# A change to a kernel

A Trainium2 kernel in raw Bass. Each change is traced through the code before it is run; then its result is given, and at the end why.

## The inputs

From the reference program:

~~~python
kernel_name = 'mk_hybrid_d2_jaxref_r8_2f08df'
~~~

The reference program's inputs, by name, type and shape:

~~~text
L0_attn_a_hidden_states: float32 [1, 1024, 256]
L0_attn_a_Wq: float32 [256, 256]
L0_attn_a_bq: float32 [256]
L0_attn_a_Wk: float32 [256, 256]
L0_attn_a_bk: float32 [256]
L0_attn_a_Wv: float32 [256, 256]
L0_attn_a_bv: float32 [256]
L0_attn_a_Wo: float32 [256, 256]
L0_attn_a_bo: float32 [256]
L0_attn_a_truth_gate: float32 [1]
L0_attn_a_balance_gate: float32 [1]
L0_attn_a_order_gate: float32 [1]
L0_attn_a_justice_gate: float32 [1]
L0_attn_a_harmony_gate: float32 [1]
L0_attn_b_Wq: float32 [256, 192]
L0_attn_b_Wk: float32 [256, 192]
L0_attn_b_Wv: float32 [256, 384]
L0_attn_b_Wa: float32 [256, 6]
L0_attn_b_Wb: float32 [256, 6]
L0_attn_b_Wg: float32 [256, 384]
L0_attn_b_Wo: float32 [384, 256]
L0_attn_b_conv_wq: float32 [192, 4]
L0_attn_b_conv_wk: float32 [192, 4]
L0_attn_b_conv_wv: float32 [384, 4]
L0_attn_b_A_log: float32 [6]
L0_attn_b_dt_bias: float32 [6]
L0_attn_b_norm_weight: float32 [64]
L0_ffn_W_up: float32 [1024, 256]
L0_ffn_W_gate: float32 [1024, 256]
L0_ffn_W_down: float32 [256, 1024]
L1_attn_a_key: float32 [2, 256, 256]
L1_attn_a_value: float32 [2, 256, 256]
L1_attn_a_Wqkv: float32 [768, 256]
L1_attn_a_Wproj: float32 [256, 256]
L1_attn_a_bproj: float32 [256]
L1_attn_b_Wqd: float32 [256, 64]
L1_attn_b_Wqu: float32 [64, 256]
L1_attn_b_Wqr: float32 [64, 1024]
L1_attn_b_Wkvd: float32 [256, 64]
L1_attn_b_Wku: float32 [64, 256]
L1_attn_b_Wvu: float32 [64, 256]
L1_attn_b_Wkr: float32 [256, 64]
L1_attn_b_Wo: float32 [256, 256]
L1_ffn_gate_w: float32 [8, 256]
L1_ffn_w_up: float32 [704, 256]
L1_ffn_w_gate: float32 [704, 256]
L1_ffn_w_down: float32 [256, 704]
L1_ffn_up_A: float32 [8, 16, 256]
L1_ffn_up_B: float32 [8, 704, 16]
L1_ffn_gate_A: float32 [8, 16, 256]
L1_ffn_gate_B: float32 [8, 704, 16]
L1_ffn_down_A: float32 [8, 16, 704]
L1_ffn_down_B: float32 [8, 256, 16]
~~~

## The kernel

This version passes the check below. Parts that the changes do not touch are left out, as marked.

~~~python
from contextlib import ExitStack
import numpy as np
import concourse.bass as bass
from concourse import mybir
F32 = mybir.dt.float32
BF16 = mybir.dt.bfloat16
U32 = mybir.dt.uint32
ALU = mybir.AluOpType
ACT = mybir.ActivationFunctionType
AX = mybir.AxisListType
P = 128
S = 1024
D = 256
NT = S // P
KT = D // P
HALF = 512
NH2 = S // HALF
HEADS = 16
HD = D // HEADS
# ... lines 20 to 26 left out
        self.ident = self.sb("identity", [P, P], F32)
        self.ones = self.sb("ones_row", [1, P], F32)
        self.ones_sq = self.sb("ones_square", [P, P], F32)
# ... lines 30 to 37 left out
        self.psum = self.ps("psum", [P, 8, HALF], F32)
# ... lines 39 to 43 left out
    def sem(self, name):
        self.n += 1
        self.sems.append(self.nc.alloc_semaphore(f"{name}_{self.n}"))
        return self.sems[-1]
# ... lines 48 to 55 left out
class Norm:
    PAIRS, BEHIND = NT // 2, 3
    def __init__(self, core, tag, scope, room=None):
        self.core, sem = core, lambda n: core.sem(f"{tag}_next_{n}")
# ... lines 60 to 65 left out
        core = self.core
# ... lines 67 to 76 left out
        core, two = self.core, slice(2 * p, 2 * p + 2)
# ... lines 78 to 85 left out
    def act(self, act):
        core = self.core
# ... lines 88 to 91 left out
        for p in range(self.PAIRS):
# ... lines 93 to 96 left out
            act.activation(self.xn[:, 2 * p, :], core.X[:, 2 * p, :], ACT.Identity, bias=core.shift[:, 2 * p:2 * p + 1],
                           scale=core.rstd[:, 2 * p:2 * p + 1]).then_inc(self.xn_even, 1)
# ... lines 99 to 116 left out
def load_inputs(nc, core, x_dram, loads):
    X, ident = core.X, core.ident
    zeroed, made = core.sem("ident_zeroed"), core.sem("consts_made")
# ... lines 120 to 164 left out
def ternary_weights(nc, core, scope, w, loaded):
    scale = core.sb("ternary_scales", [P, 3], F32, scope)
# ... lines 167 to 169 left out
    flat = [ups[:].rearrange("p k n -> p (k n)"), gates[:].rearrange("p k n -> p (k n)"),
# ... lines 171 to 205 left out
def ternary_ffn(nc, core, tag, weights, loads):
    scale, ups, gates, downs = weights
    X, XNT, psum = core.X, core.XNT, core.psum
    sem = lambda n: core.sem(tag + n)
# ... lines 210 to 212 left out
    with ExitStack() as tmp:
# ... lines 214 to 220 left out
        cols = lambda half: slice(half * HALF, (half + 1) * HALF)
        units = [(e, half) for half in range(NH2) for e in range(NE)]
        with nc.Block() as block:
# ... lines 224 to 252 left out
            def _(act):
# ... lines 254 to 259 left out
                for u in range(len(units) + 2):
                    if u < len(units):
# ... lines 262 to 264 left out
                        act.activation(sil[:, u % 2, :], psum[:, 2 * (u % 2), :], ACT.Silu,
                                       scale=scale[:, 0:1]).then_inc(act_done, 1)
# ... lines 267 to 317 left out
def attention_heads(nc, core, tag, causal, V, O, q_max, k_max, keys, queries, shift_row, exp_kw,
                    shift_dt, mask=None, head_loads=None, prep=None, rope=None):
    psum, ident = core.psum, core.ident
    sem = lambda n: core.sem(f"{tag}_{n}")
# ... lines 322 to 588 left out
def attention16(nc, core, tag, early, wv_d, wo_d, biases, gates, pos_d, next_loads):
    X, XNT, psum, ident = core.X, core.XNT, core.psum, core.ident
    sem = lambda n: core.sem(f"{tag}_{n}")
    wq, wk, first_loaded, _ = early
    with ExitStack() as tmp:
# ... lines 594 to 596 left out
        with ExitStack() as tmp2:
# ... lines 598 to 613 left out
            hi, r1, mid, lo = (sem(n) for n in ("high", "rest", "middle", "low"))
# ... lines 615 to 630 left out
            class Prep:
# ... lines 632 to 666 left out
                def act(act):
                    def keep_full(n, half):
# ... lines 669 to 673 left out
                        scale = HD ** -0.5 if gates is None else esc[:]
                        act.activation(full[:, n % 2, half * HALF:(half + 1) * HALF],
                                       psum[:, 2 * (n % 2) + half, :], ACT.Identity,
                                       bias=bqk[:, which, f:f + 1] if gates is not None else 0.0,
                                       scale=1.0 if which else scale).then_inc(full_done, 1)
# ... lines 679 to 684 left out
                    def keep_v(t):
                        act.wait_ge(v_ready, 2 * (t // 2) + 2)
                        act.activation(V[:, t, :, 0:HD], psum[:, 4 + t // 2, (t % 2) * D:(t % 2 + 1) * D].rearrange(
                            "p (h d) -> p h d", d=HD), ACT.Copy,
                            scale=1.0 if gates is None else ebias[:, t:t + 1]).then_inc(v_done, 1)
# ... lines 690 to 723 left out
                def dve(dve):
                    if gates is not None:
                        dve.wait_ge(gates_in, 1)
                        dve.tensor_scalar(ebias[:], pos[:], g3[:, 1:2], 0.05, ALU.mult, ALU.mult).then_inc(factor_in, 1)
                        dve.tensor_scalar(esc[:], g3[:, 0:1], -0.1 / HD ** 0.5, 1.0 / HD ** 0.5,
                                          ALU.mult, ALU.add).then_inc(scale_done, 1)
# ... lines 730 to 736 left out
                def pool(pool):
# ... lines 738 to 740 left out
                    else:
                        pool.wait_ge(factor_done, 1)
                        pool.tensor_copy(V[:, :, :, HD], ebias[:].unsqueeze(2).broadcast_to([P, NT, HEADS])).then_inc(pads, 1)
# ... lines 744 to 750 left out
                    for t in range(NT):
                        pool.tensor_tensor(X[:, t, :], X[:, t, :], bo[:], ALU.add).then_inc(bias_in, 1)
            class Stacks:
                @staticmethod
                def stack(sp, h):
                    f, rows = h // 8, slice((h % 8) * HD, (h % 8 + 1) * HD)
# ... lines 757 to 762 left out
                    first_of = lambda o, u, r, k: sp.dma_start(
                        o[r, h, :], parts[rows, u, 0:k, :]).then_inc(stacked[h % STACK_SEMS], 16)
                    sp.wait_ge(hi, n + 1)
                    copies(QS, f, 0, ROWS_012, 3)
                    sp.wait_ge(hi, n + 2)
# ... lines 768 to 772 left out
                    sp.wait_ge(lo, n + 1)
                    copies(QS, f, 2, ROWS_0, 1)
                    sp.wait_ge(lo, n + 2)
# ... lines 776 to 798 left out
def project_out(nc, core, tag, O, wo, next_loads, tiles=KT, OT=None, xn=None):
    X, psum, ident = core.X, core.psum, core.ident
    turned, kept, ready, added = (core.sem(f"{tag}_{n}") for n in ("o_turned", "o_features", "proj", "added"))
    with ExitStack() as tmp:
        OT = core.sb("attended_features", [P, tiles, S], F32, tmp) if OT is None else OT
        norm = Norm(core, tag, tmp, xn)
        with nc.Block() as block:
# ... lines 806 to 810 left out
            def _(pe):
                for n in range(NH2 * tiles):
# ... lines 813 to 815 left out
                    for i in range(4):
                        t = 4 * half + i
                        last = pe.transpose(psum[:, n % 4, i * P:(i + 1) * P], O[:, t, f * P:(f + 1) * P], ident[:])
# ... lines 819 to 829 left out
            def _(act):
                for n in range(NH2 * tiles):
                    half, f = n // tiles, n % tiles
                    act.wait_ge(turned, n + 1)
                    act.activation(OT[:, f, half * HALF:(half + 1) * HALF], psum[:, n % 4, :],
                                   ACT.Copy).then_inc(kept, 1)
                norm.act(act)
            @block.vector
            def _(dve):
                for t in range(NT):
                    dve.wait_ge(ready, t + 1)
                    dve.tensor_tensor(X[:, t, :], psum[:, 4 + t % 4, 0:D], X[:, t, :], ALU.add).then_inc(added, 1)
                    dve.wait_ge(added, t + 1)
                    norm.dve(dve, t)
GH, GK, GV = 6, 32, 64
QKW, VWD = GH * GK, GH * GV
# ... lines 846 to 852 stand in the diff
GFIRST = (0, GCH[0])
NBT = 3
CB = GH * (S // P) // NBT
MASKED = -30000.0
# ... lines 857 to 871 left out
def gated_delta(nc, core, tag, d, early):
    X, XNT, psum, ident = core.X, core.XNT, core.psum, core.ident
    sem = lambda n: core.sem(f"{tag}_{n}")
    with ExitStack() as tmp:
        sb = lambda n, shape, dt=F32: core.sb(n, shape, dt, tmp)
        SG = sb("silu_gate", [P, NT, VWD])
        KBE = sb("k_beta_eg", [P, NT, GH, GK])
# ... lines 879 to 885 left out
        tri = sb("upper_ones", [P, P])
        QET = sb("qe_features", [P, 2, S])
        wload = sem("wo_loaded")
        with ExitStack() as mid_scope:
# ... lines 890 to 897 stand in the diff
            t_eye, swept = sem("t_set_to_identity"), [sem(f"swept_{n}") for n in range(NG)]
            compact, laid, t_turned = ([sem(f"{name}_{n}") for n in range(NG)] for name in
                                       ("diagonals_compact", "a_blocks_laid", "t_blocks_turned"))
            slot_of = lambda c: (0, c) if c < GCH[0] else (1, c - GCH[0])
            def compact_diagonals(act, pair):
                n, s = slot_of(2 * NT * pair)
                for q in range(4):
# ... lines 905 to 931 stand in the diff
            QN = sbn("q_normed", [P, NT, GH, GK])
            fk = sbn("key_factors", [P, 5, NT, GH])
            beta = sbn("beta", [P, NT, GH])
            GT = sbn("g_sums_rows", [NT * GH, P])
# ... lines 936 to 938 left out
            with ExitStack() as tmp2:
# ... lines 940 to 943 left out
                with ExitStack() as tmp3:
                    sb3 = lambda n, shape, dt=F32: core.sb(n, shape, dt, tmp3)
                    wqkv, wgab, cw, loaded, _ = early
                    Y = PT[:].rearrange("p (f a) n -> p f (a n)", f=NF)
# ... lines 948 to 954 stand in the diff
                        sp.dma_start(dtb[:], d["dt"].rearrange("(a n) -> a n", a=1).broadcast_to([P, GH])
                                     ).then_inc(head_loads, 16)
                        sp.dma_start(alog[:], d["alog"].rearrange("(a n) -> a n", a=1).broadcast_to([P, GH])
                                     ).then_inc(head_loads, 16)
                    with nc.Block() as block:
# ... lines 960 to 965 left out
                        def _(pool):
                            pool.affine_select(out=tri[:], in_=core.ones_sq[:], compare_op=ALU.is_ge, fill=0.0,
                                               base=0, pattern=[[1, P]], channel_multiplier=-1).then_inc(tri_made, 1)
                        @block.tensor
                        def _(pe):
                            pe.wait_ge(loaded, 16 * 5)
                            def project(f):
                                if f >= 2:
                                    pe.wait_ge(conv, TAPS - 1 + (TAPS - 1) * (f - 2))
                                for half in range(NH2):
                                    for k in range(KT):
                                        last = pe.matmul(psum[:, 2 * (f % 2) + half, :],
                                                         wqkv[:, k, f * P:(f + 1) * P],
                                                         XNT[:, k, half * HALF:(half + 1) * HALF],
                                                         start=(k == 0), stop=(k == KT - 1))
                                last.then_inc(proj, 1)
                            def turn(f):
                                pe.wait_ge(silu, f + 1)
                                for half in range(NH2):
# ... lines 985 to 987 left out
                                    for i in range(4):
                                        t = 4 * half + i
                                        last = pe.transpose(psum[:, 4 + n % 2, i * P:(i + 1) * P],
                                                            Y[:, f, t * P:(t + 1) * P], ident[:])
# ... lines 992 to 1009 left out
                        def _(act):
# ... lines 1011 to 1014 left out
                            for f in range(NF + 1):
                                if f < NF:
                                    act.wait_ge(proj, f + 1)
                                    act.activation(Y[:, f, :], psum[:, 2 * (f % 2):2 * (f % 2) + 2, :
                                                                    ].rearrange("p a n -> p (a n)"),
                                                   ACT.Copy, scale=cw[:, f, TAPS - 1:TAPS]).then_inc(tapped, 1)
                                if f >= 1:
                                    act.wait_ge(conv, (TAPS - 1) * f)
                                    act.activation(Y[:, f - 1, :], Y[:, f - 1, :], ACT.Silu).then_inc(silu, 1)
                                    for half in range(NH2):
                                        n = 2 * (f - 1) + half
                                        act.wait_ge(turned, n + 1)
                                        act.activation(YT[:, 4 * half:4 * half + 4, (f - 1) * P:f * P],
                                                       psum[:, 4 + n % 2, :].rearrange("p (t n) -> p t n", t=4),
                                                       ACT.Copy).then_inc(kept, 1)
                                gate(f)
                            for t in range(NF + 1, NT):
                                gate(t)
                        @block.vector
                        def _(dve):
                            def keep_ab(t):
# ... lines 1036 to 1041 stand in the diff
                                for i in range(1, TAPS):
                                    if i > 1:
                                        dve.wait_ge(conv, (TAPS - 1) * f + i - 1)
                                    dve.scalar_tensor_tensor(Y[:, f, i:], src[:, 0:S - i],
                                                             cw[:, f, TAPS - 1 - i:TAPS - i], Y[:, f, i:],
                                                             ALU.mult, ALU.add).then_inc(conv, 1)
# ... lines 1048 to 1051 left out
                with ExitStack() as tmp3:
# ... lines 1053 to 1062 left out
                    with nc.Block() as block:
                        @block.sync
                        def _(sp):
                            sp.wait_ge(gt_kept, 1)
                            sp.dma_start(g_scratch, GT[:]).then_inc(g_stored, 16)
                            sp.wait_ge(g_stored, 16)
                            for h in range(GH):
                                sp.dma_start(EA[:, h * NT:(h + 1) * NT, :],
# ... lines 1071 to 1077 stand in the diff
                        def _(pe):
                            pe.wait_ge(to_pe, 1)
                            gf = g[:].rearrange("p t h -> p (t h)")
                            pe.matmul(psum[:, 0, 0:NT * GH], tri[:], gf, start=True, stop=True).then_inc(from_pe, 1)
                            pe.matmul(psum[:, 1, 0:NT * GH], core.ones_sq[:], gf, start=True, stop=True).then_inc(from_pe, 1)
                            pe.wait_ge(aux, 3)
                            pe.transpose(psum[0:NT * GH, 2, 0:P], G[:].rearrange("p t h -> p (t h)"), ident[:]
                                         ).then_inc(gt_in, 1)
                        @block.scalar
                        def _(act):
                            act.activation(ea[:], alog[:], ACT.Exp).then_inc(from_act, 1)
                            act.activation(eb[:], AB[:, :, GH:], ACT.Exp, scale=-1.0).then_inc(from_act, 1)
                            act.wait_ge(aux, 1)
                            act.activation(e[:], ax[:], ACT.Exp, scale=-1.0).then_inc(from_act, 1)
# ... lines 1092 to 1099 left out
                            act.activation(GT[:], psum[0:NT * GH, 2, 0:P], ACT.Copy).then_inc(gt_kept, 1)
# ... lines 1101 to 1103 left out
                        def _(dve):
# ... lines 1105 to 1109 left out
                            link(dve.tensor_tensor(x[:], AB[:, :, 0:GH], dtb[:].unsqueeze(1).broadcast_to([P, NT, GH]), ALU.add))
# ... lines 1111 to 1113 left out
                            dve.reduce_sum(ss[:].rearrange("p t h -> p (t h)"),
                                           sq[:].rearrange("p t (h c) -> p (t h) c", c=GK), AX.X).then_inc(sq_done, 1)
                            dve.wait_ge(from_act, 3)
                            dve.tensor_scalar(u[:], e[:], 1.0, None, ALU.add).then_inc(aux, 1)
# ... lines 1118 to 1138 left out
                            for h in range(GH):
                                rows = slice(32 * (h % 4), 32 * (h % 4) + 32)
# ... lines 1141 to 1149 left out
            with ExitStack() as tmp2:
# ... lines 1151 to 1165 left out
                with nc.Block() as block:
                    @block.gpsimd
                    def _(pool):
                        pool.memset(AD[1][:, GCH[1]:, :], 0.0)
                        pool.tensor_scalar(mask[:], tri[:], -MASKED, MASKED, ALU.mult, ALU.add).then_inc(masked, 1)
                        for i, (o, src, f, w) in enumerate(((QE, QE, fk[:, 1], GK), (KBE[:], KD, fk[:, 3], GK))):
                            pool.tensor_tensor(o, src, f.unsqueeze(3).broadcast_to([P, NT, GH, w]), ALU.mult).then_inc(scaled, 1)
                        pool.wait_ge(scaled, 2)
                        for o, f, w in ((KD, fk[:, 4], GK), (BV, beta[:], GV)):
                            pool.tensor_tensor(o, o, f.unsqueeze(3).broadcast_to([P, NT, GH, w]), ALU.mult).then_inc(scaled, 1)
                    @block.tensor
                    def _(pe):
# ... lines 1178 to 1189 left out
                        def p_and_a(n):
# ... lines 1191 to 1194 left out
                            for j in range(4):
                                cols = slice((4 * half + j) * P, (4 * half + j + 1) * P)
                                for i, (h, _) in enumerate(pairs[n]):
                                    rows = slice(32 * (h % 4), 32 * (h % 4) + 32)
# ... lines 1199 to 1209 left out
                    def _(act):
                        def keep(n):
# ... lines 1212 to 1214 left out
                            act.activation(o[0:w, f, half * HALF:(half + 1) * HALF], psum[0:w, n % 2, :],
                                           ACT.Copy).then_inc(kept, 1)
                        for n in range(EACH):
                            keep(n)
                        for n, b in enumerate(blocks):
                            act.wait_ge(e_sub, n + 1)
                            act.activation(EA[:, of(b)], EA[:, of(b)], ACT.Exp).then_inc(e_exp, 1)
# ... lines 1222 to 1228 left out
                    def _(dve):
                        dve.wait_ge(masked, 1)
                        for n in range(len(blocks) + 1):
                            if n < len(blocks):
                                h, half = blocks[n]
                                dve.wait_ge(g_spread[h], 16)
                                for j in range(4):
                                    c = NT * h + 4 * half + j
                                    last = dve.scalar_tensor_tensor(EA[:, c], EA[:, c], G[:, 4 * half + j, h:h + 1], mask[:],
                                                                    ALU.subtract, ALU.min)
                                last.then_inc(e_sub, 1)
                            if n >= 1:
# ... lines 1241 to 1244 left out
                                dve.tensor_tensor(four(PT[:, c]), slot(n - 1)[:, :, :, 0], four(EA[:, c]),
                                                  ALU.mult).then_inc(p_done, 1)
                                dve.wait_ge(p_done, n)
                                dve.scalar_tensor_tensor(four(EA[:, c]), slot(n - 1)[:, :, :, 1], -1.0, four(EA[:, c]),
                                                         ALU.mult, ALU.mult).then_inc(a_done, 1)
            norm_scope.close()
            TT = core.sb("t_inverse_transposed", [P, GH * NT, P], F32, mid_scope)
            nWT = core.sb("minus_w_features", [P, 2, S], F32, mid_scope)
            with ExitStack() as tmp2:
# ... lines 1254 to 1264 stand in the diff
                half_bank = lambda b: psum[:, 2 * (b % BANKS):2 * (b % BANKS) + 2, :].rearrange("p a (c n) -> p (a c) n", n=P // 2)[:, 0:CB]
                lo, hi = slice(0, P // 2), slice(P // 2, P)
                BANKS = 3
                UB = CB // 4
                def t_rows(q, c):
                    n, s = slot_of(c)
                    return AD[n][group(q), s, :]
# ... lines 1272 to 1299 stand in the diff
                                                     t_rows(q, c), start=True, stop=True)
                            last.then_inc(x_in, 1)
                        def y32(b):
                            pe.wait_ge(x_kept, 2 * (b + 1))
                            for i, c in enumerate(chunks(b)):
                                pe.matmul(bank(b, 0)[group(1), i], t_columns(1, c), X32[group(1), b, i],
                                          start=True, stop=True)
                            for i, c in enumerate(chunks(b)):
                                for q in (1, 3):
                                    last = pe.matmul(bank(b, 1)[group(q - 1), i], X32[group(q), b, i],
# ... lines 1310 to 1401 stand in the diff
                        dve.tensor_copy(TT[lo, blk(2), hi], half_bank(2)[lo]).then_inc(y64_kept, 1)
            O = core.sb("delta_out", [P, NT, VWD], F32, mid_scope)
            wo = core.sb("delta_wo", [P, 3, D], F32, mid_scope)
            with ExitStack() as tmp2:
                sb2 = lambda n, shape, dt=F32: core.sb(n, shape, dt, tmp2)
                St = sb2("state", [P, 2, GV])
                SD = EA.rearrange("p c n -> p (c n)")[:, 0:16 * GV].rearrange("p (a f h n) -> p a f h n", a=2, f=2, h=4)
                own = sb2("own_block", [P, 4, GV])
# ... lines 1410 to 1414 left out
                with nc.Block() as block:
# ... lines 1416 to 1421 left out
                    def _(pe):
                        def by_state(o, lhsT, t):
                            for f, (w, nh) in enumerate(WID):
# ... lines 1425 to 1428 left out
                        def u_from_v(t):
                            if t >= 2:
                                pe.wait_ge(u_kept, t - 1)
                            for h in range(GH):
                                pe.matmul(psum[:, t % 2, h * GV:(h + 1) * GV], TT[:, h * NT + t, :], BV[:, t, h, :],
                                          start=(h == 0), stop=False, skip_group_check=True)
                        u_from_v(0)
                        for t in range(NT):
                            pe.wait_ge(blocked, 2 * t + 2)
                            by_state(psum[:, t % 2, 0:VWD], nWT, t).then_inc(u_in, 1)
# ... lines 1439 to 1441 left out
                            for h in range(GH):
                                rows = slice(32 * (h % 4), 32 * (h % 4) + 32)
# ... lines 1444 to 1454 left out
                    def _(dve):
# ... lines 1456 to 1460 left out
                        for t in range(NT):
# ... lines 1462 to 1469 left out
                            for f, (w, nh) in enumerate(WID):
                                dve.scalar_tensor_tensor(St[0:w, f, :], St[0:w, f, :], ETH[0:w, f, t:t + 1],
                                                         psum[0:w, 4 + t % 2, f * GV:(f + 1) * GV],
                                                         ALU.mult, ALU.add).then_inc(s_done, 1)
# ... lines 1474 to 1480 left out
                    def _(act):
                        for t in range(NT):
                            act.wait_ge(o_in, t + 1)
                            act.activation(O[:, t, :], psum[:, 2 + t % 2, 0:VWD], ACT.Copy).then_inc(o_kept, 1)
            with ExitStack() as tmp2:
# ... lines 1486 to 1489 left out
                with nc.Block() as block:
                    @block.gpsimd
                    def _(pool):
                        for t in range(NT):
                            pool.tensor_tensor(SG[:, t].rearrange("p (h c) -> p h c", c=GV),
                                               SG[:, t].rearrange("p (h c) -> p h c", c=GV),
                                               nw[:].unsqueeze(1).broadcast_to([P, GH, GV]), ALU.mult).then_inc(sw, 1)
# ... lines 1497 to 1501 left out
                    def _(dve):
# ... lines 1503 to 1509 left out
                        dve.tensor_scalar(ms[:], ms[:], 1.0 / GV, RMS_EPS, ALU.mult, ALU.add).then_inc(to_act, 1)
# ... lines 1511 to 1522 left out
TOPK = 2
# ... lines 1524 to 1550 left out
def routed_ffn(nc, core, tag, w, router_loaded, loaded, all_loaded, next_loads, out_dram=None):
    X, XNT, psum, ident = core.X, core.XNT, core.psum, core.ident
    sem = lambda n: core.sem(f"{tag}_{n}")
    with ExitStack() as tmp:
        sb = lambda n, shape, dt=F32: core.sb(n, shape, dt, tmp)
        MASK = sb("expert_mask", [P, TOPK, S])
        CB = sb("weight_rows", [P, TOPK, S])
# ... lines 1558 to 1560 left out
        with ExitStack() as tmp2:
# ... lines 1562 to 1578 left out
            NP, BUF = len(pairs), 3
            steps = [(0, 0)] + [s for p in range(1, NP) for s in ((p, 0), (p - 1, 1))] + [(NP - 1, 1)]
# ... lines 1581 to 1793 left out
LAT, RD = 64, 64
# ... lines 1795 to 1808 left out
def latent_attention(nc, core, tag, d, early, next_loads):
    X, XNT, psum, ident = core.X, core.XNT, core.psum, core.ident
    sem = lambda n: core.sem(f"{tag}_{n}")
    SC = float(1.0 / np.sqrt(np.float32(HD + RD)))
    w1, wplain, first_loaded, _ = early
    with ExitStack() as tmp:
# ... lines 1815 to 1817 left out
        with ExitStack() as tmpA:
# ... lines 1819 to 1851 left out
            class Prep:
                @staticmethod
                def plain(pe, u, half):
                    out, _, f = PLAIN[u]
                    rows = slice(0, LAT) if out is qT else slice(LAT, P)
# ... lines 1857 to 1969 left out
            class Rope:
                FIRST, BETWEEN, AT, AHEAD = (0, 1), {3: 2, 9: 3}, 5, 4
                @staticmethod
                def pe(pe, h, bank, ring_in):
                    if h == 0:
                        pe.wait_ge(rot, 4)
                    for half in range(NH2):
                        rows, source = (slice(0, LAT), L) if half == 0 else (slice(LAT, P), L2)
# ... lines 1978 to 1994 left out
                def add(pool, h, half):
# ... lines 1996 to 2076 left out
        core = Core(nc, ctx)
# ... lines 2078 to 2164 left out
~~~

## The check

Each version is built for the chip and then run in the instruction-level simulator with its race detector on. The run must end, and the outputs must be finite and agree with the reference within bounds. A version can fail by a data race, a semaphore race, a deadlock, NaN or inf, wrong values, a read of memory that it has not written, or a refusal by the build. The simulator fills memory that was never written with NaN and refuses most reads of bytes that still belong to an earlier tile. The race detector takes semaphore waits and drains, with what follows from them, as order. Queue order serves between TensorE's matmuls and transposes, except in the row-tile case below; on another engine it does not order a compute instruction's write after an earlier compute instruction's read, whatever the distance. It also counts as data races, when nothing orders them, two engines on one PSUM bank and 32-partition quadrant, reads included; two matmuls from different row tiles of one tiling mode into one bank and quadrant; and two Pool instructions in which different Q7 cores both read or both write the same 16 partitions, the cores being counted from each operand's start partition. A wait on an engine's compute instruction covers its earlier compute instructions. Most reads of SBUF or PSUM bytes last written under another tensor's name are refused, padding included.

## Change 1, to the kernel above

~~~diff
--- before.py
+++ after.py
@@ -846,7 +846,8 @@
 FW = 2 * QKW + VWD
 NF = FW // P
 TAPS = 4
-T32 = 32
+T32, T16 = 32, 16
+BLOCK = T32 * T32
 GROUP_HEADS = (4, 2)
 NG = len(GROUP_HEADS)
 GCH = tuple(h * (S // P) for h in GROUP_HEADS)
@@ -890,8 +891,11 @@
             sbm = lambda n, shape, dt=F32: core.sb(n, shape, dt, mid_scope)
             PT = sbm("p_by_key", [P, GH * NT, P])
             EA = core.arena[:, 0:EA_ARENA].rearrange("p (c n) -> p c n", n=P)
-            MA, TB = ([sbm(f"{name}_{n}", [P, T32, T32]) for n in range(NG)] for name in ("minus_a_blocks", "t_blocks"))
-            outer = sbm("outer_products", [P, (T32 // 2) ** 2])
+            flat = {name: [sbm(f"{name}_{n}", [P, BLOCK + T32]) for n in range(NG)] for name in ("minus_a_blocks", "t_blocks")}
+            MA, TB = ([a[:, 0:BLOCK].rearrange("p (i t) -> p i t", t=T32) for a in flat[name]]
+                      for name in ("minus_a_blocks", "t_blocks"))
+            outer = sbm("outer_products", [P, 2 * (T16 // 2) ** 2])
+            low_half, high_half = sbm("rows_below_16", [P, 1]), sbm("rows_from_16", [P, 1])
             AD = [sbm("diagonal_blocks", [P, T32, T32]),
                   core.arena[:, EA_ARENA:EA_ARENA + T32 * T32].rearrange("p (c n) -> p c n", n=T32)]
             group = lambda q: slice(q * T32, (q + 1) * T32)
@@ -905,27 +909,32 @@
                     act.activation(AD[n][group(q), s:s + 2 * NT, :], EA[group(q), 2 * NT * pair:2 * NT * (pair + 1), group(q)],
                                    ACT.Copy).then_inc(compact[n], 1)
             def lay_a_blocks(dve, n):
-                dve.transpose(MA[n][:].rearrange("p j t -> p t j"), AD[n][:].rearrange("p c t -> p t c")).then_inc(laid[n], 1)
+                dve.transpose(MA[n].rearrange("p j t -> p t j"), AD[n][:].rearrange("p c t -> p t c")).then_inc(laid[n], 1)
             def turn_t_blocks(dve, n):
-                dve.transpose(MA[n][:].rearrange("p c t -> p t c"), TB[n][:]).then_inc(t_turned[n], 1)
-                dve.transpose(AD[n][:].rearrange("p c j -> p j c"), TB[n][:].rearrange("p t j -> p j t")
+                dve.transpose(AD[n][:].rearrange("p c j -> p j c"), TB[n].rearrange("p t j -> p j t")
                               ).then_inc(t_turned[n], 1)
-            def substitute(dve, n):
+                dve.transpose(MA[n].rearrange("p c t -> p t c"), TB[n]).then_inc(t_turned[n], 1)
+            def diagonal(a):
+                return a[:].rearrange("p (d r) -> p d r", d=2)[:, :, 0:T16 * T32].rearrange("p d (t j) -> p d t j", j=T32)
+            def substitute(dve, n, steps):
                 step = swept[n]
-                dve.wait_ge(t_eye, 16 * NG)
-                dve.wait_ge(laid[n], 1)
-                for i in range(T32 - 1):
-                    rows, cols = T32 - 1 - i, i + 1
-                    prod = outer[:, 0:rows * cols].rearrange("p (t j) -> p t j", j=cols)
+                a, t = diagonal(flat["minus_a_blocks"][n]), diagonal(flat["t_blocks"][n])
+                if 0 in steps:
+                    dve.wait_ge(t_eye, 16 * NG)
+                    dve.wait_ge(laid[n], 1)
+                for i in steps:
+                    rows, cols = T16 - 1 - i, i + 1
+                    prod = outer[:, 0:2 * rows * cols].rearrange("p (d t j) -> p d t j", d=2, j=cols)
                     if i:
                         dve.wait_ge(step, 2 * i)
-                    dve.tensor_tensor(prod, MA[n][:, i, i + 1:].unsqueeze(2).broadcast_to([P, rows, cols]),
-                                      TB[n][:, i, 0:cols].unsqueeze(1).broadcast_to([P, rows, cols]),
+                    dve.tensor_tensor(prod, a[:, :, i, i + 1:T16].unsqueeze(3).broadcast_to([P, 2, rows, cols]),
+                                      t[:, :, i, 0:cols].unsqueeze(2).broadcast_to([P, 2, rows, cols]),
                                       ALU.mult).then_inc(step, 1)
                     dve.wait_ge(step, 2 * i + 1)
-                    dve.tensor_tensor(TB[n][:, i + 1:, 0:cols], TB[n][:, i + 1:, 0:cols], prod,
+                    dve.tensor_tensor(t[:, :, i + 1:, 0:cols], t[:, :, i + 1:, 0:cols], prod,
                                       ALU.add).then_inc(step, 1)
-                dve.wait_ge(step, 2 * (T32 - 1))
+                if T16 - 2 in steps:
+                    dve.wait_ge(step, 2 * (T16 - 1))
             norm_scope = ExitStack()
             sbn = lambda n, shape, dt=F32: core.sb(n, shape, dt, norm_scope)
             KN, KB = sbn("k_normed", [P, NT, GH, GK]), sbn("k_beta", [P, NT, GH, GK])
@@ -948,7 +957,7 @@
                     proj, tapped, conv = sem("proj"), sem("tap"), sem("conv")
                     silu, turned, kept = sem("silu"), sem("turned"), sem("kept")
                     gate_in, gate_out, ab_out = sem("gate_in"), sem("gate_out"), sem("ab_out")
-                    tri_made = sem("tri")
+                    tri_made, halves_made = sem("tri"), sem("halves_made")
                     def loads(sp):
                         sp.dma_start(nw[:], d["nw"].rearrange("(a n) -> a n", a=1).broadcast_to([P, GV])
                                      ).then_inc(wload, 16)
@@ -1036,6 +1045,10 @@
                                 dve.wait_ge(gate_in, t + 1)
                                 dve.wait_ge(gate_out, t + 1)
                                 dve.tensor_copy(AB[:, t, :], psum[:, 6 + t % 2, VWD:VWD + 2 * GH]).then_inc(ab_out, 1)
+                            dve.tensor_reduce(low_half[:], ident[:].rearrange("p (q a) -> p q a", a=T32)[:, :, 0:T16],
+                                              AX.XY, ALU.add).then_inc(halves_made, 1)
+                            dve.wait_ge(halves_made, 1)
+                            dve.tensor_scalar(high_half[:], low_half[:], -1.0, 1.0, ALU.mult, ALU.add)
                             for f in range(NF):
                                 dve.wait_ge(tapped, f + 1)
                                 src = psum[:, 2 * (f % 2):2 * (f % 2) + 2, :].rearrange("p a n -> p (a n)")
@@ -1071,7 +1084,7 @@
                                              g_scratch.rearrange("(a t h) n -> a h t n", a=1, h=GH)[:, h].broadcast_to([P, NT, P])
                                              ).then_inc(g_spread[h], 16)
                             for n in range(NG):
-                                sp.dma_start(TB[n][:].rearrange("p t j -> p (t j)"),
+                                sp.dma_start(flat["t_blocks"][n][:, 0:BLOCK],
                                              d["eye"].rearrange("(a n) -> a n", a=1).broadcast_to([P, T32 * T32])
                                              ).then_inc(t_eye, 16)
                         @block.tensor
@@ -1254,11 +1267,12 @@
                 sb2 = lambda n, shape, dt=F32: core.sb(n, shape, dt, tmp2)
                 T64 = sb2("t_first_half", [P, GH * NT, P // 2])
                 X32 = sb2("a_times_t", [P, NBT, CB, T32])
-                zeroed = sem("zeroed")
-                placed = sem("t_blocks_placed")
+                zeroed, kept_busy = sem("zeroed"), 4
+                x16_in, x16_kept, y16_in, t32_done = (sem(n) for n in ("x16_in", "x16_kept", "y16_in", "t32_done"))
+                rows_placed, columns_placed = sem("t_rows_placed"), sem("t_columns_placed")
                 x_in, x_kept, y_in, w_in, w_kept = (sem(n) for n in ("x_in", "x_kept", "y_in", "w_in", "w_kept"))
                 x64_in, x64_kept, y64_in, y64_kept = (sem(n) for n in ("x64_in", "x64_kept", "y64_in", "y64_kept"))
-                joined = sem("off_blocks_joined")
+                joined_first, joined = sem("first_blocks_joined"), sem("other_blocks_joined")
                 chunks = lambda b: range(b * CB, (b + 1) * CB)
                 blk = lambda b: slice(b * CB, (b + 1) * CB)
                 bank = lambda b, i: psum[:, 2 * (b % BANKS) + i, 0:CB * T32].rearrange("p (c n) -> p c n", n=T32)
@@ -1272,28 +1286,77 @@
                 def t_columns(q, c):
                     n, s = slot_of(c)
                     return MA[n][group(q), s, :]
+                X16 = lambda b: X32[:, b].rearrange("p c n -> p (c n)")
+                sixteen = lambda a: a.rearrange("p (c n) -> p c n", n=T16)
+                def keep_busy(pe, bank_of, n):
+                    ones = core.ones_sq[:].bitcast(BF16)
+                    for _ in range(n):
+                        pe.matmul(psum[:, bank_of, 0:2 * P], ones[:, 0:P], ones, start=True, stop=True)
+                def keep_x16(act, b):
+                    act.wait_ge(x16_in, b + 1)
+                    act.activation(X16(b)[:, 0:CB * T16], psum[:, 2 * b, 0:CB * T16], ACT.Copy).then_inc(x16_kept, 1)
+                def add_y16(dve, b):
+                    n, s = slot_of(b * CB)
+                    y = psum[:, 2 * b + 1, :]
+                    dve.wait_ge(y16_in, b + 1)
+                    for o, half, mine, cols in ((AD[n], high_half, y[:, 0:CB * T16], slice(0, T16)),
+                                                (MA[n], low_half, y[:, CB * T16:], slice(T16, T32))):
+                        dve.scalar_tensor_tensor(o[:, s:s + CB, cols], sixteen(mine), half[:, 0:1], o[:, s:s + CB, cols],
+                                                 ALU.mult, ALU.add).then_inc(t32_done, 1)
+                def place_rows(copy, b, **kw):
+                    n, s = slot_of(b * CB)
+                    for q in (0, 1):
+                        copy(T64[group(q), blk(b), group(q)], AD[n][group(q), s:s + CB, :], **kw).then_inc(rows_placed, 1)
+                def place_columns(copy, b, **kw):
+                    n, s = slot_of(b * CB)
+                    for q in range(4):
+                        copy(TT[group(q), blk(b), group(q)], MA[n][group(q), s:s + CB, :], **kw).then_inc(columns_placed, 1)
+                def join_first(copy, b, **kw):
+                    copy(T64[group(1), blk(b), group(0)], bank(b, 0)[group(1)], **kw).then_inc(joined_first, 1)
                 def join(copy, b, **kw):
-                    copy(T64[group(1), blk(b), group(0)], bank(b, 0)[group(1)], **kw).then_inc(joined, 1)
                     for q in (0, 2):
                         copy(TT[group(q), blk(b), group(q + 1)], bank(b, 1)[group(q)], **kw).then_inc(joined, 1)
                 with nc.Block() as block:
                     @block.tensor
                     def _(pe):
-                        def w_features(b):
-                            pe.wait_ge(y64_kept, b + 1)
-                            pe.wait_ge(placed, 6 * b + 6)
-                            for u in range(UB * b, UB * (b + 1)):
-                                h, half = u // 2, u % 2
-                                rows = slice(32 * (h % 4), 32 * (h % 4) + 32)
-                                if u >= 2:
-                                    pe.wait_ge(w_kept, u - 1)
-                                for j in range(4):
-                                    t = 4 * half + j
-                                    last = pe.matmul(psum[rows, 6 + u % 2, j * P:(j + 1) * P], KBE[:, t, h, :],
-                                                     TT[:, h * NT + t, :], start=True, stop=True)
-                                last.then_inc(w_in, 1)
+                        def w_features(u):
+                            b = u // UB
+                            if u % UB == 0:
+                                pe.wait_ge(y64_kept, b + 1)
+                                pe.wait_ge(columns_placed, 4 * b + 4)
+                                pe.wait_ge(joined, 2 * b + 2)
+                            h, half = u // 2, u % 2
+                            rows = slice(32 * (h % 4), 32 * (h % 4) + 32)
+                            if u >= 2:
+                                pe.wait_ge(w_kept, u - 1)
+                            for j in range(4):
+                                t = 4 * half + j
+                                last = pe.matmul(psum[rows, 6 + u % 2, j * P:(j + 1) * P], KBE[:, t, h, :],
+                                                 TT[:, h * NT + t, :], start=True, stop=True)
+                            last.then_inc(w_in, 1)
+                        def x16(b):
+                            pe.wait_ge(t_turned[slot_of(b * CB)[0]], 1)
+                            for i, c in enumerate(chunks(b)):
+                                for q in range(4):
+                                    last = pe.matmul(psum[group(q), 2 * b, i * T16:(i + 1) * T16], EA[group(q), c, group(q)],
+                                                     t_rows(q, c)[:, 0:T16], start=True, stop=True)
+                            last.then_inc(x16_in, 1)
+                        def y16(b):
+                            pe.wait_ge(t_turned[slot_of(b * CB)[0]], 2)
+                            pe.wait_ge(zeroed, 1)
+                            pe.wait_ge(x16_kept, b + 1)
+                            y = lambda q, i: psum[group(q), 2 * b + 1, i * T16:(i + 1) * T16]
+                            for i, c in enumerate(chunks(b)):
+                                for q in range(4):
+                                    pe.matmul(y(q, i), t_columns(q, c), X16(b)[group(q), i * T16:(i + 1) * T16],
+                                              start=True, stop=True)
+                            for i, c in enumerate(chunks(b)):
+                                for q in range(4):
+                                    last = pe.matmul(y(q, CB + i), X16(b)[group(q), i * T16:i * T16 + T32],
+                                                     t_columns(q, c)[:, T16:], start=True, stop=True)
+                            last.then_inc(y16_in, 1)
                         def x32(b):
-                            pe.wait_ge(t_turned[slot_of(b * CB)[0]], 2)
+                            pe.wait_ge(t32_done, 2 * b + 2)
                             for i, c in enumerate(chunks(b)):
                                 for q in (0, 2):
                                     last = pe.matmul(bank(b, 0)[group(q + 1), i], EA[group(q), c, group(q + 1)],
@@ -1310,92 +1373,117 @@
                                                      t_columns(q, c), start=True, stop=True)
                             last.then_inc(y_in, 1)
                         def x64(b):
-                            pe.wait_ge(zeroed, 4)
-                            pe.wait_ge(placed, 6 * b + 2)
-                            pe.wait_ge(joined, 3 * (b + 1))
+                            pe.wait_ge(zeroed, 5)
+                            pe.wait_ge(rows_placed, 2 * b + 2)
+                            pe.wait_ge(joined_first, b + 1)
+                            pe.wait_ge(joined, 2 * b + 2)
                             for i, c in enumerate(chunks(b)):
                                 last = pe.matmul(half_bank(b)[hi, i], EA[lo, c, hi], T64[lo, c], start=True, stop=True)
                             last.then_inc(x64_in, 1)
                         def y64(b):
                             pe.wait_ge(x64_kept, b + 1)
-                            pe.wait_ge(placed, 6 * b + 4)
+                            pe.wait_ge(columns_placed, 4 * b + 4)
                             for i, c in enumerate(chunks(b)):
                                 last = pe.matmul(half_bank(b)[lo, i], T64[hi, c], TT[hi, c, hi], start=True, stop=True)
                             last.then_inc(y64_in, 1)
-                        for stage in (x32, y32, x64, y64):
+                        pe.wait_ge(swept[0], T16)
+                        keep_busy(pe, 6, 5 * kept_busy)
+                        for stage in (x16, y16, x32, y32, x64, y64):
                             for b in range(2):
                                 stage(b)
+                        x16(2)
+                        w_features(0)
+                        y16(2)
+                        w_features(1)
                         x32(2)
-                        w_features(0)
+                        w_features(2)
                         y32(2)
-                        w_features(1)
+                        w_features(3)
+                        w_features(4)
                         x64(2)
+                        w_features(5)
+                        w_features(6)
                         y64(2)
-                        w_features(2)
+                        for u in range(7, NBT * UB):
+                            w_features(u)
+                        pe.wait_ge(w_kept, NBT * UB - 2)
+                        keep_busy(pe, 6, 2 * kept_busy)
                     @block.scalar
                     def _(act):
-                        def keep_w(b):
-                            for u in range(UB * b, UB * (b + 1)):
-                                h, half = u // 2, u % 2
-                                rows = slice(32 * (h % 4), 32 * (h % 4) + 32)
-                                act.wait_ge(w_in, u + 1)
-                                act.activation(nWT[rows, h // 4, half * HALF:(half + 1) * HALF],
-                                               psum[rows, 6 + u % 2, :], ACT.Copy, scale=-1.0).then_inc(w_kept, 1)
+                        def keep_w(u):
+                            h, half = u // 2, u % 2
+                            rows = slice(32 * (h % 4), 32 * (h % 4) + 32)
+                            act.wait_ge(w_in, u + 1)
+                            act.activation(nWT[rows, h // 4, half * HALF:(half + 1) * HALF],
+                                           psum[rows, 6 + u % 2, :], ACT.Copy, scale=-1.0).then_inc(w_kept, 1)
                         def keep_x32(b):
                             act.wait_ge(x_in, b + 1)
                             for q in (1, 3):
                                 act.activation(X32[group(q), b], bank(b, 0)[group(q)], ACT.Copy).then_inc(x_kept, 1)
-                        def place_t(b, qs):
-                            n, s = slot_of(b * CB)
-                            act.wait_ge(t_turned[n], 2)
-                            for q in qs:
-                                act.activation(T64[group(q), blk(b), group(q)], AD[n][group(q), s:s + CB, :],
-                                               ACT.Copy).then_inc(placed, 1)
-                        def place_t_columns(b, qs):
-                            n, s = slot_of(b * CB)
-                            for q in qs:
-                                act.activation(TT[group(q), blk(b), group(q)], MA[n][group(q), s:s + CB, :],
-                                               ACT.Copy).then_inc(placed, 1)
                         def keep_x64(b):
                             act.wait_ge(x64_in, b + 1)
                             act.activation(T64[hi, blk(b)], half_bank(b)[hi], ACT.Copy).then_inc(x64_kept, 1)
+                        copy = dict(func=ACT.Copy)
+                        act.activation(X32[:].rearrange("p b c n -> p b (c n)")[:, :, CB * T16:(CB + 1) * T16],
+                                       core.ones_sq[:, 0:T16].unsqueeze(1).broadcast_to([P, NBT, T16]),
+                                       ACT.Copy, scale=0.0).then_inc(zeroed, 1)
                         compact_diagonals(act, 2)
-                        for o in (TT[hi, :, lo], TT[group(1), :, group(0)], TT[group(3), :, group(2)],
-                                  T64[group(0), :, group(1)]):
+                        for o in (T64[group(0), :, group(1)], TT[group(1), :, group(0)], TT[group(3), :, group(2)],
+                                  TT[hi, :, lo]):
                             rows, _, n = o.shape
                             act.activation(o, core.ones_sq[P - rows:, 0:n].unsqueeze(1).broadcast_to([rows, GH * NT, n]),
                                            ACT.Copy, scale=0.0).then_inc(zeroed, 1)
-                        keep_x32(0)
-                        place_t(0, (0, 1))
-                        keep_x32(1)
-                        place_t_columns(0, (2, 3, 0, 1))
-                        act.wait_ge(y_in, 1)
-                        join(act.activation, 0, func=ACT.Copy)
-                        place_t(1, (0, 1))
-                        act.wait_ge(y_in, 2)
-                        join(act.activation, 1, func=ACT.Copy)
-                        keep_x64(0)
-                        place_t_columns(1, (2, 3, 0, 1))
-                        keep_x64(1)
                         for b in range(2):
-                            act.wait_ge(y64_in, b + 1)
-                            act.activation(TT[lo, blk(b), hi], half_bank(b)[lo], ACT.Copy).then_inc(y64_kept, 1)
+                            keep_x16(act, b)
+                        for b in range(2):
+                            act.wait_ge(t32_done, 2 * b + 2)
+                            place_rows(act.activation, b, **copy)
+                            keep_x32(b)
+                        for b in range(2):
+                            act.wait_ge(y_in, b + 1)
+                            join_first(act.activation, b, **copy)
+                            if b == 0:
+                                join(act.activation, b, **copy)
+                        for b in range(2):
+                            keep_x64(b)
+                        keep_x16(act, 2)
+                        act.wait_ge(y64_in, 1)
+                        act.activation(TT[lo, blk(0), hi], half_bank(0)[lo], ACT.Copy).then_inc(y64_kept, 1)
+                        keep_w(0)
+                        keep_w(1)
                         keep_x32(2)
-                        place_t(2, (0, 1))
-                        keep_w(0)
-                        place_t_columns(2, (2, 3, 0, 1))
-                        keep_w(1)
+                        keep_w(2)
+                        act.wait_ge(y_in, 3)
+                        join_first(act.activation, 2, **copy)
+                        for u in (3, 4):
+                            keep_w(u)
                         keep_x64(2)
-                        keep_w(2)
+                        for u in range(5, NBT * UB):
+                            keep_w(u)
                     @block.vector
                     def _(dve):
                         lay_a_blocks(dve, 0)
-                        substitute(dve, 0)
+                        substitute(dve, 0, range(T16 - 1))
                         turn_t_blocks(dve, 0)
                         dve.wait_ge(compact[1], 4)
                         lay_a_blocks(dve, 1)
-                        substitute(dve, 1)
+                        substitute(dve, 1, range(0, 5))
+                        add_y16(dve, 0)
+                        substitute(dve, 1, range(5, 9))
+                        add_y16(dve, 1)
+                        substitute(dve, 1, range(9, T16 - 1))
                         turn_t_blocks(dve, 1)
+                        for b in range(2):
+                            place_columns(dve.tensor_copy, b)
+                            if b == 0:
+                                dve.wait_ge(y_in, 2)
+                                join(dve.tensor_copy, 1)
+                        dve.wait_ge(y64_in, 2)
+                        dve.tensor_copy(TT[lo, blk(1), hi], half_bank(1)[lo]).then_inc(y64_kept, 1)
+                        add_y16(dve, 2)
+                        dve.wait_ge(t32_done, 6)
+                        place_rows(dve.tensor_copy, 2)
+                        place_columns(dve.tensor_copy, 2)
                         dve.wait_ge(y_in, 3)
                         join(dve.tensor_copy, 2)
                         dve.wait_ge(y64_in, 3)
~~~

### Trace

**Step 1. Hunks in order.**
- Constants: `T32, T16 = 32, 16`, `BLOCK = 1024`.
- Buffers: `flat` holds four [P, 1056] tiles. `MA` and `TB` become views of them. `outer` shrinks to 128 columns, and `low_half` and `high_half` are new.
- `turn_t_blocks` now writes AD first, then MA. `substitute` sweeps two 16-blocks together, over a range of steps.
- `halves_made`: DVE builds the two half masks from `ident`.
- The `eye` load targets `flat["t_blocks"]`.
- Solve block: `placed` splits into `rows_placed` and `columns_placed`, and `joined` into `joined_first` and `joined`. New semaphores are `x16_in`, `x16_kept`, `y16_in` and `t32_done`. `zeroed` now ends at 5.
- PE: `x16`, `y16`, `keep_busy` in bank 6, and `w_features(u)` per unit in banks 6 and 7.
- ACT and DVE: the placing, joining and y64 copies are shared out anew.

**Step 2. The 16-block views.** `diagonal` splits 1056 into 2 × 528, and 528 = 16·32 + 16, which is row 16, column 16. The second view ends at 528 + 512 = 1040, inside 1056. At i = 0, rows = 15 and cols = 1. At i = 7, rows·cols = 8·8 = 64, so 128 products fill `outer` exactly. At i = 14, rows = 1 and cols = 15. The largest column used is 15, so nothing leaves the diagonal block. The tile's trailing 32 columns are not touched.

**Step 3. Sweep counts.** Each step increments twice: 2·15 = 30, and `dve.wait_ge(step, 2 * (T16 - 1))` asks for 30. For group 1 the ranges 0–4, 5–8 and 9–14 cover 0–14. Each resumed range begins with `dve.wait_ge(step, 2 * i)`, which orders reuse of `outer`. PE's `pe.wait_ge(swept[0], T16)` asks for 16 of 30, so it is met.

**Step 4. Half masks.** `ident` viewed as p, 4, 32 and cut to 0:16 sums to 1 where p mod 32 < 16. `halves_made` orders the read of `low_half`. `high_half` carries no increment, but its reader is on DVE two `nc.Block()`s later, with waits and block ends between. No fault is shown here.

**Step 5. Does `y16` read unwritten bytes?** `X16(b)[group(q), i * T16:i * T16 + T32]` at i = 15 reads 240:272. `keep_x16` writes 0:256, and the first `zeroed` activation writes 256:272 with scale 0.0. `pe.wait_ge(zeroed, 1)` is met only by that first ACT increment. Outputs run to (16 + 15 + 1)·16 = 512, one bank. Each quadrant q is written from row tile q only. These reads and banks hold.

**Step 6. `add_y16` against PE.** Chunks 0–15, 16–31 and 32–47 map to slots (0, 0–15), (0, 16–31) and (1, 0–15). `add_y16(0)` changes slots 0–15 after `y16_in` ≥ 1, while `x16(1)` and `y16(1)` read slots 16–31. `x32(b)` waits `t32_done` 2b + 2, all from DVE. Writes and reads stay apart.

**Step 7. Who increments `joined`?** `join` gives 2 per batch. ACT runs `if b == 0: join(act.activation, b, **copy)`, and DVE runs `join(dve.tensor_copy, 1)` and later `join(dve.tensor_copy, 2)`. PE's `x64(0)` asks `pe.wait_ge(joined, 2)`.

Is ACT's batch-0 pair ordered before DVE's batch-1 pair? DVE's gate is `dve.wait_ge(y_in, 2)`, raised by `y32(1)`. That stage waits `x_kept` 4, from `keep_x32(0)` and `keep_x32(1)`, which ACT issues before `join(0)`. No edge runs from ACT's `join(0)` to DVE. The earlier `place_columns(0)` on DVE waits on nothing from ACT's join either.

So the value 2 can come from ACT 2 + DVE 0, from 1 + 1, or from 0 + 2. `joined_first` ≥ 1 covers only the ACT copy before `join(0)`. The wait can be met by different increments, which is a semaphore race at `x64(0)`. In the old code the only DVE join was batch 2, whose `y_in` 3 came after `x64(1)` had waited for ACT's six.

**Step 8. `y64_kept` has the same shape.** ACT raises it for batch 0 after `keep_x64(1)` and `keep_x16(act, 2)`, then `act.wait_ge(y64_in, 1)`. DVE raises it for batch 1 after `dve.wait_ge(y64_in, 2)`. PE issues `y64(1)`, `x16(2)`, then `w_features(0)`, which asks `y64_kept` ≥ 1. ACT must first see `x16(2)` finish, while DVE needs only `y64(1)`, so DVE's increment can well arrive first. Then `w_features(0)` reads `TT[lo, blk(0), hi]` before ACT has written it. This second ambiguity reaches real data.

**Step 9. `rows_placed`, `columns_placed`, `t32_done`.** `rows_placed` gets ACT 4, then DVE 2. DVE's pair comes after `y64_in` 2, so after `x64(0)` and `x64(1)` took their waits of 2 and 4. `columns_placed` and `t32_done` are DVE only. These counts are unambiguous.

**Step 10. `keep_busy`.** `ones_sq` bitcast to BF16 is [128, 256], and the output `psum[:, 6, 0:256]` fits one bank. The first burst meets no reader in this block until unit 0.

At the end, CB = 6·8/3 = 16, UB = 4, and there are 12 units. `pe.wait_ge(w_kept, NBT * UB - 2)` asks 10, meaning units 0–9 are kept. Unit 10 lies in bank 6 + 10 % 2 = 6, rows 32–63, and its keep makes the count 11. The closing burst therefore writes bank 6 while ACT's `keep_w(10)` may still be reading or waiting to read it. The Trainium skill's PSUM page treats two engines on one bank and quadrant as a collision. `w_features(11)` already waited for 10, so this wait adds nothing. It is a data race at the block's end.

**Step 11. Deadlock.** ACT's `keep_x16(2)` needs `x16(2)`, which follows `y64(1)`. `y64(1)` needs `x64_kept` 2, issued earlier on ACT. DVE's `join(1)` needs only `y32(1)`. No cycle appears.

**Step 12. Weighing.** Three faults stand. `joined` is ambiguous at `x64(0)`, `y64_kept` is ambiguous at `w_features(0)`, and the final `keep_busy` overwrites bank 6 before unit 10 is kept. The two semaphore faults hold whatever the schedule, since no edge orders ACT's increments against DVE's, and they are met well before the last burst. A data race on TT or bank 6 is the nearest rival. The forecast is a semaphore race, met first at the `joined` wait of `x64(0)`.

Verdict before the run: it fails with a semaphore race (chance of passing: 4 in 100).

### Result

The version failed with a semaphore race.

~~~text
SemaphoreRace: DVE (I-8046) increments semaphore 165:gd_other_blocks_joined_253 from 2 to 3 and is not ordered after PE (I-7366)'s wait for it >= 2, which can be met by Activation (I-7859) (incremented it to 1), Activation (I-7860) (incremented it to 2) and also by Activation (I-7859) (incremented it to 1) and this update: on hardware the wait may pass after either.
~~~

## Trying a fix

Step 7 found this: semaphore 165 is `joined`, I-7366 is the wait for 2 in `x64(0)`, I-7859 and I-7860 are ACT's `join(0)`, and I-8046 is DVE's `join(1)`. DVE must wait for ACT's pair; steps 8 and 10 are mended alongside.

~~~diff
--- before.py
+++ after.py
@@ -1407,5 +1407,5 @@
                         for u in range(7, NBT * UB):
                             w_features(u)
-                        pe.wait_ge(w_kept, NBT * UB - 2)
+                        pe.wait_ge(w_kept, NBT * UB - 1)
                         keep_busy(pe, 6, 2 * kept_busy)
                     @block.scalar
@@ -1478,6 +1478,8 @@
                             if b == 0:
                                 dve.wait_ge(y_in, 2)
+                                dve.wait_ge(joined, 2)
                                 join(dve.tensor_copy, 1)
                         dve.wait_ge(y64_in, 2)
+                        dve.wait_ge(y64_kept, 1)
                         dve.tensor_copy(TT[lo, blk(1), hi], half_bank(1)[lo]).then_inc(y64_kept, 1)
                         add_y16(dve, 2)
~~~

DVE's increments of `joined` and `y64_kept` now follow the ACT increments that PE counts, and the closing burst waits for unit 10 in bank 6. The new risk is deadlock: ACT's `join(0)` needs only `y32(0)` and earlier work, and its y64 copy needs `x16(2)`, which waits for nothing later on DVE. No cycle follows. A fault in a left-out line remains possible. Chance of passing: 88 in 100.

The patched version passed the check.

The run confirms the `joined` repair; the patched version was not run on a chip. The patch cures the fault: DVE's increments now follow the ACT increments that PE counts. It gives up overlap between copies to disjoint bytes, and DVE's batch-1 y64 copy now also waits behind `keep_x16(act, 2)`. A semaphore per batch would keep that overlap. The `y64_kept` and `w_kept` hunks were not tested alone.

## Why change 1 failed

The deciding rule stands behind the message: an increment that the wait did not count, but that can meet it in place of one it counted, must be ordered after the wait, or after the increments it counted. DVE's batch-1 pair was ordered after neither. In the kernel before the change, DVE joined only batch 2, after `y_in` 3, which followed `x64(1)`'s wait for ACT's six.

The results on a chip could be wrong. `half_bank(0)` covers both banks of batch 0, and `x64(0)` writes partitions 64 to 127, where ACT's second copy, `bank(b, 1)[group(2)]`, may still be reading. The Trainium skill's PSUM page calls this a collision with wrong data (not run).

The trace in hindsight. The forecast was right. Step 7 decided it, and the message shows the 1 + 1 case it listed. Step 4 is false in "two `nc.Block()`s later": the printed blocks after the mask's own are the block that stores `g_scratch`, the p-and-a block and then the solve block, so its reader is in the third. Its conclusion of no fault stands.

Step 8's `y64_kept` ambiguity and step 10's bank 6 burst follow from the code, but the message does not report them. The patched version mends both: DVE waits for `y64_kept` 1 before its batch-1 copy, and the closing burst waits for `w_kept` 11, which includes unit 10. Steps 9 and 11 found no fault, and the patched version leaves the counts of step 9 as they were and ran to its end.

To carry over. When a change moves one batch's increments of a shared counting semaphore to another engine, list every combination of increments that can reach each wait's value, and look for an edge ordering the second engine's increments after the wait or after the first engine's increments that it counts. Check also that the first engine's reads of a PSUM bank are ordered before the matmul that rewrites it, by that wait or by another edge.
